# Gated graph convolution with batch norm, residual and layer norm

A Trainium2 kernel in raw Bass, and a series of changes to it. Each change is traced through the code, then its result is given.

The kernel sorts edge records by 128-node source block: the vector engine ranks the edges, the scalar engine stages records, and the Pool queue scatters them into `records`. Meanwhile the tensor engine builds a source table kept in SBUF and a `dst_table` stored in DRAM. A software pipeline then runs 208 groups of four 128-edge tiles: SP loads records into a four-slot ring, Pool gathers rows of `dst_table`, the tensor engine forms `z_ps`, the vector engine adds the gathered rows to give `z`, the scalar and vector engines evaluate the sigmoid and softplus through `neg` and `parts`, and one-hot matmuls sum `message` into `sum_ps`, which the vector engine adds into `agg`. A last phase applies batch norm, the softplus, the residual and layer norm in seven column chunks. The order between engines comes from counting semaphores, and so does most of the order between dependent instructions of one engine.

## The reference

~~~python
import numpy as np
import jax
import jax.numpy as jnp
def _softmax(x, axis=-1):
    return jax.nn.softmax(x, axis=axis)
def _gelu(x):
    return jax.nn.gelu(x, approximate=True)
def _silu(x):
    return jax.nn.silu(x)
def _sigmoid(x):
    return jax.nn.sigmoid(x)
def _layernorm(x, axis=-1, eps=1e-05):
    m = jnp.mean(x, axis=axis, keepdims=True)
    v = jnp.var(x, axis=axis, keepdims=True)
    return (x - m) / jnp.sqrt(v + eps)
def _scatter_add(tgt, idx, src, axis=0):
    return tgt.at[idx].add(src)
def _segment_sum(src, seg, n):
    return jax.ops.segment_sum(src, seg, n)
kernel_name = 'mk_gnn_resnorm_d1_gnn_r8_7d9113'
def setup_inputs(seed: int=0):
    np.random.seed(seed)
    _w = jnp.asarray
    def _rec_inputs():
        import jax
        import jax.numpy as jnp
        _gk = jax.random.key(seed)
        x = -0.000202 + 1 * jax.random.normal(jax.random.fold_in(_gk, 1), (6250, 128), jnp.float32)
        src = jax.random.randint(jax.random.fold_in(_gk, 2), (100000,), 0, 6250, jnp.int32)
        dst = jax.random.randint(jax.random.fold_in(_gk, 3), (100000,), 0, 6250, jnp.int32)
        _o = jnp.argsort(dst, stable=True)
        src = src[_o]
        dst = dst[_o]
        edge_attr_10 = 0.000254407 + 0.99978 * jax.random.normal(jax.random.fold_in(_gk, 11), (100000, 10), jnp.float32)
        return (x, src, dst, edge_attr_10)
    x, src, dst, edge_attr_10 = _rec_inputs()
    def _L0_gnn_setup():
        import jax, jax.numpy as jnp
        import numpy as np
        N_NODES = 6250
        N_EDGES = 100000
        NODE_DIM = 128
        EDGE_DIM = 10
        IN_DIM = 2 * NODE_DIM + EDGE_DIM
        BN_EPS = 1e-05
        key = jax.random.key(seed)
        ks = jax.random.split(key, 8)
        h = jax.random.normal(ks[0], (N_NODES, NODE_DIM), dtype=jnp.float32)
        edge_index = jax.random.randint(ks[1], (2, N_EDGES), 0, N_NODES, dtype=jnp.int64)
        edge_feat = jax.random.normal(ks[2], (N_EDGES, EDGE_DIM), dtype=jnp.float32)
        scale = 1.0 / np.sqrt(IN_DIM)
        gate_w = jax.random.normal(ks[3], (IN_DIM, NODE_DIM), dtype=jnp.float32) * scale
        gate_b = jax.random.normal(ks[4], (NODE_DIM,), dtype=jnp.float32) * scale
        cand_w = jax.random.normal(ks[5], (IN_DIM, NODE_DIM), dtype=jnp.float32) * scale
        cand_b = jax.random.normal(ks[6], (NODE_DIM,), dtype=jnp.float32) * scale
        bn_gamma = jnp.ones((NODE_DIM,), dtype=jnp.float32)
        bn_beta = jnp.zeros((NODE_DIM,), dtype=jnp.float32)
        return {'h': h, 'edge_index': edge_index, 'edge_feat': edge_feat, 'gate_w': gate_w, 'gate_b': gate_b, 'cand_w': cand_w, 'cand_b': cand_b, 'bn_gamma': bn_gamma, 'bn_beta': bn_beta}
    _L0_gnn_all = _L0_gnn_setup()
    _L0_gnn_in = {k: v for k, v in _L0_gnn_all.items() if k in ('gate_w', 'gate_b', 'cand_w', 'cand_b', 'bn_gamma', 'bn_beta')}
    del _L0_gnn_all
    return {'x': x, 'src': src, 'dst': dst, 'edge_attr_10': edge_attr_10, 'L0_gnn_gate_w': _L0_gnn_in['gate_w'], 'L0_gnn_gate_b': _L0_gnn_in['gate_b'], 'L0_gnn_cand_w': _L0_gnn_in['cand_w'], 'L0_gnn_cand_b': _L0_gnn_in['cand_b'], 'L0_gnn_bn_gamma': _L0_gnn_in['bn_gamma'], 'L0_gnn_bn_beta': _L0_gnn_in['bn_beta']}
def reference(x, src, dst, edge_attr_10, L0_gnn_gate_w, L0_gnn_gate_b, L0_gnn_cand_w, L0_gnn_cand_b, L0_gnn_bn_gamma, L0_gnn_bn_beta):
    import jax
    import jax.numpy as jnp
    def _L0_gnn_ref(h, edge_index, edge_feat, gate_w, gate_b, cand_w, cand_b, bn_gamma, bn_beta):
        import jax, jax.numpy as jnp
        import numpy as np
        N_NODES = 6250
        N_EDGES = 100000
        NODE_DIM = 128
        EDGE_DIM = 10
        IN_DIM = 2 * NODE_DIM + EDGE_DIM
        BN_EPS = 1e-05
        src = edge_index[0]
        dst = edge_index[1]
        z = jnp.concatenate([h[src], h[dst], edge_feat], axis=1)
        g = jax.nn.sigmoid(z @ gate_w + gate_b)
        c = jax.nn.softplus(z @ cand_w + cand_b)
        m = g * c
        agg = jax.ops.segment_sum(m, src, num_segments=h.shape[0])
        mean = jnp.mean(agg, axis=0)
        var = jnp.var(agg, axis=0)
        agg_bn = (agg - mean) * jax.lax.rsqrt(var + BN_EPS) * bn_gamma + bn_beta
        return jax.nn.softplus(h + agg_bn)
    edge_index = jnp.stack([src, dst])
    x = _layernorm(x + _L0_gnn_ref(x, edge_index, edge_attr_10, L0_gnn_gate_w, L0_gnn_gate_b, L0_gnn_cand_w, L0_gnn_cand_b, L0_gnn_bn_gamma, L0_gnn_bn_beta), axis=-1)
    return x
_drawn_inputs = setup_inputs
def setup_inputs(seed=0):
    import zlib
    import numpy as np
    out = dict(_drawn_inputs(seed))
    spreads = {'L0_gnn_bn_gamma': (1.0, 0.2), 'L0_gnn_bn_beta': (0.0, 0.1)}
    factors = {'L0_gnn_gate_b': 8.0, 'L0_gnn_cand_b': 8.0}
    for name, (base, spread) in spreads.items():
        noise = np.random.default_rng([zlib.crc32(name.encode()), seed]).standard_normal(out[name].shape)
        drawn = base * np.exp(spread * noise) if base else spread * noise
        out[name] = jnp.asarray(drawn.astype(out[name].dtype))
    for name, factor in factors.items():
        out[name] = (out[name] * factor).astype(out[name].dtype)
    return out
~~~

## The kernel

This version passes the check below.

~~~python
from contextlib import ExitStack
import concourse.bass as bass
from concourse import mybir
P = 128
ALU = mybir.AluOpType
ACT = mybir.ActivationFunctionType
F32 = mybir.dt.float32
BF16 = mybir.dt.bfloat16
I32 = mybir.dt.int32
U32 = mybir.dt.uint32
AX_X = mybir.AxisListType.X
BN_EPS = 1e-5
LN_EPS = 1e-5
def gnn_kernel(nc, x, src, dst, edge_attr, gate_w, gate_b, cand_w, cand_b, gamma, beta, out):
    N, D = x.shape
    E, A = edge_attr.shape
    D2 = 2 * D
    NB = -(-N // P)
    LAST = N - (NB - 1) * P
    assert D == P and NB % 2 == 1 and NB % 7 == 0
    CH = 17
    EP = -(-E // (P * 2 * CH)) * 2 * CH
    TAIL = E - (P - 1) * EP
    assert 0 < TAIL <= EP
    STAGES = EP // CH
    COLS = [(0, 6 * CH), (6 * CH, EP)]
    REC = A + 2
    LO, DST = A, A + 1
    G = 4
    RING = 4
    OHR = 8
    tiles = (E + NB * (P - 1)) // P
    GROUPS = -(-tiles // (G * OHR)) * OHR
    T = GROUPS * G
    ITERS = GROUPS // OHR
    GROWS = G * P
    SPARE = T * P
    assert EP - TAIL <= P
    GH = G.bit_length() - 1
    FILL = 8
    FROWS = T // FILL
    NCH = 7
    CB = NB // NCH
    CW = CB * D
    with ExitStack() as ctx:
        def sb(name, shape, dt=F32):
            return ctx.enter_context(nc.sbuf_tensor(name, shape, dt))
        def psum(name, shape, dt=F32):
            return ctx.enter_context(nc.psum_tensor(name, shape, dt))
        def sem(name):
            return ctx.enter_context(nc.semaphore(name))
        records = nc.dram_tensor("records", [SPARE + GROWS * P // G, REC], F32, kind="Internal").ap()
        dst_table = nc.dram_tensor("dst_table", [NB * P, D2], F32, kind="Internal").ap()
        ident = sb("ident", [P, P])
        below = sb("below", [P, P])
        upto = sb("upto", [P, P])
        ones = sb("ones", [P, P])
        node_iota = sb("node_iota", [P, P])
        tile_iota = sb("tile_iota", [NB, T])
        w_src = sb("w_src", [P, D2])
        w_dst = sb("w_dst", [P, D2])
        w_edge = sb("w_edge", [A + 1, D2])
        gamma_row = sb("gamma_row", [1, D2])
        gb = sb("gb", [P, D2])
        src_i = sb("src_i", [P, EP], I32)
        dst_i = sb("dst_i", [P, EP], I32)
        lo_i = sb("lo_i", [P, EP], I32)
        lo_f = sb("lo_f", [P, EP])
        hi_f = sb("hi_f", [P, EP], BF16)
        eq = sb("eq", [P, EP], mybir.dt.int16)
        eqb = sb("eqb", [P, EP], BF16)
        cum = sb("cum", [P, EP])
        pos = sb("pos", [P, EP])
        row_i = sb("row_i", [P, EP], I32)
        count = sb("count", [P, NB])
        first = sb("first", [P, NB])
        total_f = sb("total_f", [NB, 1])
        total_i = sb("total_i", [NB, 1], I32)
        block_tiles = sb("block_tiles", [NB, 1])
        block_end = sb("block_end", [NB, 1])
        tiles_below = sb("tiles_below", [NB, NB])
        begun = sb("begun", [NB, T])
        tile_block = sb("tile_block", [1, T], I32)
        stage = sb("stage", [P, 2, CH, REC])
        stage_row = sb("stage_row", [P, 2, CH], I32)
        fill = sb("fill", [P, FROWS, REC])
        x_in = sb("x_in", [P, 2, D])
        x_t = sb("x_t", [P, 2, D])
        src_table = sb("src_table", [P, NB * D2])
        dst_out = sb("dst_out", [P, 2, D2])
        shared = sb("shared", [P, EP * A])
        attr = shared[:, :].rearrange("p (t a) -> p t a", a=A)
        rec = sb("rec", [P, RING, G, REC])
        dst_rows = sb("dst_rows", [P, RING, G, D2])
        hot = sb("hot", [P, OHR, G * P])
        hot_t = sb("hot_t", [P, 2, G * P])
        attr_t = sb("attr_t", [A + 1, 2, G * P])
        GW = G * D2
        z = shared[:, 0:2 * GW].rearrange("p (s w) -> p s w", s=2)
        neg = shared[:, 2 * GW:4 * GW].rearrange("p (s w) -> p s w", s=2)
        parts = shared[:, 4 * GW:6 * GW].rearrange("p (s w) -> p s w", s=2)
        message = shared[:, 6 * GW:7 * GW].rearrange("p (s w) -> p s w", s=2)
        assert 7 * GW <= EP * A
        agg = sb("agg", [P, NB * D])
        xs = src_table[:, 0:NB * D]
        sq = src_table[:, NB * D:2 * NB * D]
        mean = sb("mean", [P, D])
        rstd = sb("rstd", [P, D])
        node_mean = sb("node_mean", [P, NB])
        node_rstd = sb("node_rstd", [P, NB])
        z_ps = psum("z_ps", [P, 2, GW])
        hot_ps = psum("hot_ps", [P, G * P])
        attr_ps = psum("attr_ps", [P, G * P])
        sum_ps = psum("sum_ps", [P, 2, G * D])
        S = {}
        def mk(*names):
            for n in names:
                S[n] = sem(n)
            return [S[n] for n in names]
        (src_loaded, dst_loaded, attr_loaded, weights_loaded, consts_ready, seq_done) = mk(
            "src_loaded", "dst_loaded", "attr_loaded", "weights_loaded", "consts_ready", "seq_done")
        (cleared, src_split, counted, ranked, rows_ready, base_ps, base_step) = mk(
            "cleared", "src_split", "counted", "ranked", "rows_ready", "base_ps", "base_step")
        (filled, staged, taken_up, tile_blocks_ready, gb_ps, gb_ready) = mk(
            "filled", "staged", "taken_up", "tile_blocks_ready", "gb_ps", "gb_ready")
        scattered = [sem(f"scattered{i}") for i in range(2)]
        x_loaded = [sem(f"x_loaded{i}") for i in range(2)]
        dst_stored = [sem(f"dst_stored{i}") for i in range(2)]
        (x_turned, x_t_ready, table_ps, table_out) = mk("x_turned", "x_t_ready", "table_ps", "table_out")
        rec_loaded = [sem(f"rec_loaded{i}") for i in range(RING)]
        gathered = [sem(f"gathered{i}") for i in range(RING)]
        (hot_ready, turned, hot_t_ready, z_done, z_added, neg_ready, logs_ready, parts_ready, gate_ready,
         message_ready, summed, agg_added) = mk(
            "hot_ready", "turned", "hot_t_ready", "z_done", "z_added", "neg_ready", "logs_ready", "parts_ready",
            "gate_ready", "message_ready", "summed", "agg_added")
        (xs_loaded, col_sum, mean_ready, centered, squared, sq_sum, var_ready, std_ready, f_neg, f_log, f_y,
         f_sq, f_rstd, f_out, out_stored, nstep) = mk(
            "xs_loaded", "col_sum", "mean_ready", "centered", "squared", "sq_sum", "var_ready", "std_ready", "f_neg",
            "f_log", "f_y", "f_sq", "f_rstd", "f_out", "out_stored", "nstep")
        def after(eng, semaphore, value):
            if not isinstance(value, int) or value > 0:
                eng.wait_ge(semaphore, value)
        def steps(eng, lag, step):
            for u in range(OHR):
                step(0, u)
            with eng.Fori(1, ITERS) as it:
                for u in range(OHR):
                    step(it * OHR, u)
            for u in range(lag):
                step(GROUPS, u)
        def live(base, u, lag):
            return not isinstance(base, int) or 0 <= base + u - lag < GROUPS
        def fills(base, u, lag, inc):
            return base * (inc // RING) + ((u - lag) // RING + 1) * inc
        block = ctx.enter_context(nc.Block())
        @block.sync
        def _(sp):
            sp.wait_ge(cleared, 1)
            sp.dma_start(src_i[0:P - 1, :], src[0:(P - 1) * EP].rearrange("(p t) -> p t", t=EP)).then_inc(src_loaded, 16)
            sp.dma_start(src_i[P - 1:P, 0:TAIL], src[(P - 1) * EP:E].rearrange("(p t) -> p t", p=1)).then_inc(src_loaded, 16)
            def table_block(nb, b, rows=P):
                after(sp, x_turned, nb - 1)
                sp.dma_start(x_in[0:rows, b, :], x[bass.ds(nb * P, rows), :]).then_inc(x_loaded[b], 16)
            def table_store(nb, b):
                sp.wait_ge(table_out, nb * 2 + 2)
                sp.dma_start(dst_table[bass.ds(nb * P, P), :], dst_out[:, b, :]).then_inc(dst_stored[b], 16)
            table_block(0, 0)
            table_block(1, 1)
            sp.wait_ge(cleared, 4)
            sp.dma_start(dst_i[0:P - 1, :], dst[0:(P - 1) * EP].rearrange("(p t) -> p t", t=EP)).then_inc(dst_loaded, 16)
            sp.dma_start(dst_i[P - 1:P, 0:TAIL], dst[(P - 1) * EP:E].rearrange("(p t) -> p t", p=1)).then_inc(dst_loaded, 16)
            sp.dma_start(shared[0:P - 1, :], edge_attr[0:(P - 1) * EP, :].rearrange("(p t) a -> p (t a)", t=EP)).then_inc(attr_loaded, 16)
            sp.dma_start(shared[P - 1:P, 0:TAIL * A], edge_attr[(P - 1) * EP:E, :].rearrange("(p t) a -> p (t a)", p=1)).then_inc(attr_loaded, 16)
            with sp.Fori(0, (NB - 3) // 2) as i:
                table_block(i * 2 + 2, 0)
                table_store(i * 2, 0)
                table_block(i * 2 + 3, 1)
                table_store(i * 2 + 1, 1)
            table_block(NB - 1, 0, LAST)
            table_store(NB - 3, 0)
            table_store(NB - 2, 1)
            table_store(NB - 1, 0)
            for i in range(2):
                sp.wait_ge(scattered[i], 16 * EP // 2)
            rec_in = records[0:SPARE, :].rearrange("(g p j) c -> g p (j c)", p=P, j=G)
            def load_records(base, u):
                g, r = base + u, u % RING
                after(sp, z_added, g - RING + 1)
                sp.dma_start(rec[:, r, :, :].rearrange("p j c -> p (j c)"),
                             rec_in[bass.ds(g, 1)].rearrange("g p w -> (g p) w")).then_inc(rec_loaded[r], 16)
            steps(sp, 0, load_records)
            sp.wait_ge(z_done, GROUPS)
            sp.dma_start(xs[:, 0:(NB - 1) * D].rearrange("p (b d) -> p b d", d=D),
                         x[0:(NB - 1) * P, :].rearrange("(b p) d -> p b d", p=P)).then_inc(xs_loaded, 16)
            sp.dma_start(xs[0:LAST, (NB - 1) * D:NB * D], x[(NB - 1) * P:N, :]).then_inc(xs_loaded, 16)
            for c in range(NCH):
                sp.wait_ge(f_out, c + 1)
                b0, b1 = c * CB, min((c + 1) * CB, NB - 1)
                sp.dma_start(out[b0 * P:b1 * P, :].rearrange("(b p) d -> p b d", p=P),
                             agg[:, b0 * D:b1 * D].rearrange("p (b d) -> p b d", d=D)).then_inc(out_stored, 16)
            sp.dma_start(out[(NB - 1) * P:N, :], agg[0:LAST, (NB - 1) * D:NB * D]).then_inc(out_stored, 16)
            sp.wait_ge(out_stored, 16 * (NCH + 1))
            for b in range(2):
                sp.wait_ge(dst_stored[b], 16 * ((NB + 1 - b) // 2))
        @block.gpsimd
        def _(pool):
            pool.iota(node_iota[:, :], pattern=[[1, P]], base=0, channel_multiplier=0,
                      allow_small_or_imprecise_dtypes=True).then_inc(consts_ready, 1)
            pool.iota(tile_iota[:, :], pattern=[[1, T]], base=0, channel_multiplier=0,
                      allow_small_or_imprecise_dtypes=True).then_inc(consts_ready, 1)
            pool.iota(pos[:, :], pattern=[[1, EP]], base=SPARE - TAIL, channel_multiplier=0,
                      allow_small_or_imprecise_dtypes=True).then_inc(consts_ready, 1)
            pool.memset(ones[:, :], 1.0).then_inc(consts_ready, 1)
            pool.memset(attr_t[:, :, :], 1.0).then_inc(consts_ready, 1)
            pool.wait_ge(consts_ready, 5)
            pool.affine_select(out=ident[:, :], in_=ones[:, :], compare_op=ALU.is_equal, fill=0.0, base=0,
                               pattern=[[-1, P]], channel_multiplier=1).then_inc(consts_ready, 1)
            pool.affine_select(out=below[:, :], in_=ones[:, :], compare_op=ALU.is_gt, fill=0.0, base=0,
                               pattern=[[1, P]], channel_multiplier=-1).then_inc(consts_ready, 1)
            pool.affine_select(out=upto[:, :], in_=ones[:, :], compare_op=ALU.is_ge, fill=0.0, base=0,
                               pattern=[[1, P]], channel_multiplier=-1).then_inc(consts_ready, 1)
            pool.wait_ge(filled, 16 * FILL)
            with pool.Fori(0, STAGES // 2) as i:
                for h in range(2):
                    pool.wait_ge(staged, i * 8 + (h * 4 + 4))
                    pool.sem_inc(taken_up, 1)
                    for c in range(CH):
                        pool.indirect_dma_start(
                            out=records, out_offset=bass.IndirectOffsetOnAxis(ap=stage_row[:, h, c:c + 1], axis=0),
                            in_=stage[:, h, c, :], in_offset=None).then_inc(scattered[h], 16)
            def gather(g, r, it):
                pool.wait_ge(rec_loaded[r], it)
                pool.sem_inc(taken_up, 1)
                for j in range(G):
                    pool.indirect_dma_start(
                        out=dst_rows[:, r, j, :], out_offset=None, in_=dst_table,
                        in_offset=bass.IndirectOffsetOnAxis(ap=rec[:, r, j, DST:DST + 1].bitcast(I32), axis=0),
                    ).then_inc(gathered[r], 16)
            for b in range(2):
                pool.wait_ge(dst_stored[b], 16 * ((NB + 1 - b) // 2))
            with pool.Fori(0, GROUPS // RING) as it:
                for r in range(RING):
                    gather(it * RING + r, r, it * 16 + 16)
        @block.scalar
        def _(act):
            for k, (w, b) in enumerate(((gate_w, gate_b), (cand_w, cand_b))):
                cols = slice(k * D, (k + 1) * D)
                act.dma_start(w_src[:, cols], w[0:D, :]).then_inc(weights_loaded, 16)
                act.dma_start(w_dst[:, cols], w[D:2 * D, :]).then_inc(weights_loaded, 16)
                act.dma_start(w_edge[0:A, cols], w[2 * D:2 * D + A, :]).then_inc(weights_loaded, 16)
                act.dma_start(w_edge[A:A + 1, cols], b.rearrange("(a d) -> a d", a=1)).then_inc(weights_loaded, 16)
            act.dma_start(gamma_row[:, 0:D], gamma.rearrange("(a d) -> a d", a=1)).then_inc(weights_loaded, 16)
            act.dma_start(gamma_row[:, D:D2], beta.rearrange("(a d) -> a d", a=1)).then_inc(weights_loaded, 16)
            act.wait_ge(cleared, 2)
            rec_fill = records[0:SPARE, :].rearrange("(i p r) c -> i p (r c)", p=P, r=FROWS)
            for i in range(FILL):
                act.dma_start(rec_fill[i], fill[:, :, :].rearrange("p r c -> p (r c)")).then_inc(filled, 16)
            def evacuate(nb, b, stored, rows=P):
                act.wait_ge(x_turned, nb + 1)
                nc.scalar.copy(x_t[:, b, 0:rows], hot_ps[:, b * P:b * P + rows]).then_inc(x_t_ready, 1)
                act.wait_ge(table_ps, nb + 1)
                nc.scalar.copy(src_table[:, bass.ds(nb * D2, D2)], z_ps[:, b, 0:D2]).then_inc(table_out, 1)
                after(act, dst_stored[b], stored)
                nc.scalar.copy(dst_out[:, b, :], z_ps[:, b, 512:512 + D2]).then_inc(table_out, 1)
            evacuate(0, 0, 0)
            evacuate(1, 1, 0)
            with act.Fori(1, (NB - 1) // 2) as i:
                evacuate(i * 2, 0, i * 16)
                evacuate(i * 2 + 1, 1, i * 16)
            evacuate(NB - 1, 0, NB // 2 * 16, LAST)
            act.wait_ge(dst_loaded, 32)
            act.wait_ge(attr_loaded, 32)
            def stage_columns(t0, h, i):
                after(act, scattered[h], i * (16 * CH))
                cols = bass.ds(t0, CH)
                nc.scalar.copy(stage[:, h, :, 0:A], attr[:, cols, :]).then_inc(staged, 1)
                nc.scalar.copy(stage[:, h, :, LO:LO + 1].rearrange("p t c -> p (t c)"), lo_f[:, cols]).then_inc(staged, 1)
                nc.scalar.copy(stage[:, h, :, DST:DST + 1].bitcast(I32).rearrange("p t c -> p (t c)"),
                               dst_i[:, cols]).then_inc(staged, 1)
                nc.scalar.copy(stage_row[:, h, :], row_i[:, cols]).then_inc(staged, 1)
            act.wait_ge(rows_ready, 1)
            first_stages = COLS[0][1] // CH
            for k in range(first_stages):
                stage_columns(k * CH, k % 2, k // 2)
            act.wait_ge(rows_ready, 2)
            with act.Fori(first_stages // 2, STAGES // 2) as i:
                for h in range(2):
                    stage_columns(i * (2 * CH) + h * CH, h, i)
            def step(base, u):
                s = base + u
                if live(base, u, 1):
                    act.wait_ge(turned, s)
                    after(act, z_done, s - 2)
                    b = (u - 1) % 2
                    nc.scalar.copy(hot_t[:, b, :], hot_ps[:, :])
                    nc.scalar.copy(attr_t[0:A, b, :], attr_ps[0:A, :]).then_inc(hot_t_ready, 1)
                if live(base, u, 3):
                    b = (u - 3) % 2
                    act.wait_ge(neg_ready, s - 2)
                    nc.scalar.activation(neg[:, b, :], neg[:, b, :], ACT.Exp).then_inc(logs_ready, 1)
                    act.wait_ge(logs_ready, s * 2 - 5)
                    nc.scalar.activation(neg[:, b, :], neg[:, b, :], ACT.Ln, bias=1.0).then_inc(logs_ready, 1)
                if live(base, u, 4):
                    b = (u - 4) % 2
                    act.wait_ge(parts_ready, s - 3)
                    gate = parts[:, b, :].rearrange("p (j d) -> p j d", d=D2)[:, :, 0:D]
                    nc.scalar.activation(gate, gate, ACT.Exp).then_inc(gate_ready, 1)
            steps(act, 4, step)
            for c in range(NCH):
                act.wait_ge(centered, c + 1)
                if c == 0:
                    act.wait_ge(col_sum, 1)
                nc.scalar.activation(sq[:, c * CW:(c + 1) * CW], agg[:, c * CW:(c + 1) * CW], ACT.Square).then_inc(squared, 1)
            act.wait_ge(var_ready, 1)
            nc.scalar.activation(rstd[:, :], rstd[:, :], ACT.Sqrt).then_inc(std_ready, 1)
            for c in range(NCH):
                part = sq[:, c * CW:(c + 1) * CW]
                act.wait_ge(f_neg, c + 1)
                nc.scalar.activation(part, part, ACT.Exp).then_inc(f_log, 1)
                act.wait_ge(f_log, 2 * c + 1)
                nc.scalar.activation(part, part, ACT.Ln, bias=1.0).then_inc(f_log, 1)
            for c in range(NCH):
                part = sq[:, c * CW:(c + 1) * CW]
                act.wait_ge(f_y, c + 1)
                nc.scalar.activation(part, agg[:, c * CW:(c + 1) * CW], ACT.Square).then_inc(f_sq, 1)
            act.wait_ge(f_rstd, 1)
            nc.scalar.activation(node_rstd[:, :], node_rstd[:, :], ACT.Sqrt).then_inc(f_rstd, 1)
        @block.vector
        def _(dve):
            v = nc.vector
            v.memset(src_i[:, :], NB * P).then_inc(cleared, 1)
            v.memset(fill[:, :, :], 0.0).then_inc(nstep, 1)
            dve.wait_ge(nstep, 1)
            v.memset(fill[:, :, LO:LO + 1], -1.0).then_inc(cleared, 1)
            v.memset(dst_i[96:P, TAIL:EP], 0).then_inc(cleared, 1)
            v.memset(shared[96:P, TAIL * A:EP * A], 0.0).then_inc(cleared, 1)
            dve.wait_ge(src_loaded, 32)
            v.tensor_scalar(lo_i[:, :], src_i[:, :], P - 1, None, ALU.bitwise_and).then_inc(src_split, 1)
            v.tensor_scalar(row_i[:, :], src_i[:, :], 7, None, ALU.logical_shift_right).then_inc(src_split, 1)
            dve.wait_ge(src_split, 2)
            v.tensor_copy(lo_f[:, :], lo_i[:, :]).then_inc(src_split, 1)
            v.tensor_copy(hi_f[:, :], row_i[:, :]).then_inc(src_split, 1)
            dve.wait_ge(src_split, 4)
            dve.wait_ge(consts_ready, 8)
            with dve.Fori(0, NB) as b:
                v.tensor_scalar(eqb[:, :], hi_f[:, :], node_iota[:, bass.ds(b, 1)], 0.0, ALU.is_equal, ALU.add,
                                accum_out=count[:, bass.ds(b, 1)]).then_inc(counted, 1)
                dve.wait_ge(counted, b + 1)
            v.memset(agg[:, :], 0.0).then_inc(nstep, 1)
            dve.wait_ge(base_ps, 1)
            v.tensor_scalar(total_f[:, :], attr_ps[0:NB, NB:NB + 1], float(P - 1), None, ALU.add).then_inc(base_step, 1)
            dve.wait_ge(base_step, 1)
            v.tensor_copy(total_i[:, :], total_f[:, :]).then_inc(base_step, 1)
            dve.wait_ge(base_step, 2)
            v.tensor_scalar(total_i[:, :], total_i[:, :], 7, None, ALU.logical_shift_right).then_inc(base_step, 1)
            dve.wait_ge(base_step, 3)
            v.tensor_copy(block_tiles[:, :], total_i[:, :]).then_inc(base_step, 1)
            dve.wait_ge(base_step, 4)
            v.tensor_scalar(tiles_below[:, :], below[0:NB, 0:NB], block_tiles[:, 0:1], None, ALU.mult).then_inc(base_step, 1)
            dve.wait_ge(base_ps, 2)
            v.tensor_scalar(first[:, :], attr_ps[:, 256:256 + NB], float(P), -1.0, ALU.mult, ALU.add).then_inc(base_step, 1)
            v.tensor_copy(block_end[:, :], attr_ps[0:NB, 256 + NB:257 + NB]).then_inc(base_step, 1)
            dve.wait_ge(base_step, 7)
            v.tensor_tensor(first[:, :], first[:, :], attr_ps[:, 0:NB], ALU.add).then_inc(base_step, 1)
            v.tensor_scalar(begun[:, :], tile_iota[:, :], block_end[:, 0:1], None, ALU.is_ge).then_inc(base_step, 1)
            dve.wait_ge(base_step, 9)
            for n, (t0, t1) in enumerate(COLS):
                w = t1 - t0
                with dve.Fori(0, NB) as b:
                    v.tensor_scalar(eq[:, t0:t1], hi_f[:, t0:t1], node_iota[:, bass.ds(b, 1)], None,
                                    ALU.is_equal).then_inc(ranked, 1)
                    dve.wait_ge(ranked, b * 4 + (n * NB * 4 + 1))
                    v.tensor_tensor_scan(cum[:, t0:t1], eq[:, t0:t1], eq[:, t0:t1], first[:, bass.ds(b, 1)],
                                         ALU.add, ALU.bypass).then_inc(ranked, 1)
                    dve.wait_ge(ranked, b * 4 + (n * NB * 4 + 2))
                    v.tensor_scalar(first[:, bass.ds(b, 1)], cum[:, t1 - 1:t1], 0.0, None, ALU.add).then_inc(ranked, 1)
                    v.copy_predicated(pos[:, t0:t1], eq[:, t0:t1], cum[:, t0:t1]).then_inc(ranked, 1)
                    dve.wait_ge(ranked, b * 4 + (n * NB * 4 + 4))
                done = n * 6
                v.tensor_copy(row_i[:, t0:t1], pos[:, t0:t1]).then_inc(nstep, 1)
                dve.wait_ge(nstep, done + 3)
                v.tensor_scalar(src_i[:, t0:t1], row_i[:, t0:t1], P - 1, GH, ALU.bitwise_and, ALU.logical_shift_left).then_inc(nstep, 1)
                v.tensor_scalar(lo_i[:, t0:t1], row_i[:, t0:t1], 7, G - 1, ALU.logical_shift_right, ALU.bitwise_and).then_inc(nstep, 1)
                v.tensor_scalar(row_i[:, t0:t1], row_i[:, t0:t1], 7 + GH, 7 + GH, ALU.logical_shift_right, ALU.logical_shift_left).then_inc(nstep, 1)
                dve.wait_ge(nstep, done + 6)
                v.tensor_tensor(row_i[:, t0:t1], row_i[:, t0:t1], src_i[:, t0:t1], ALU.bitwise_or).then_inc(nstep, 1)
                dve.wait_ge(nstep, done + 7)
                v.tensor_tensor(row_i[:, t0:t1], row_i[:, t0:t1], lo_i[:, t0:t1], ALU.bitwise_or).then_inc(nstep, 1)
                dve.wait_ge(nstep, done + 8)
                dve.sem_inc(rows_ready, 1)
                if n == 0:
                    dve.wait_ge(base_ps, 3)
                    v.tensor_scalar(tile_block[:, :].rearrange("p (k t) -> p k t", k=2), sum_ps[0:1, :, 0:T // 2], float(NB - 1), None, ALU.min).then_inc(tile_blocks_ready, 1)
                    dve.wait_ge(gb_ps, 1)
                    v.tensor_copy(gb[:, :], sum_ps[:, 0, 0:D2]).then_inc(gb_ready, 1)
            def step(base, u):
                s = base + u
                if live(base, u, 3):
                    r, b = (u - 3) % RING, (u - 3) % 2
                    dve.wait_ge(gathered[r], fills(base, u, 3, 16 * G))
                    dve.wait_ge(z_done, s - 2)
                    after(dve, parts_ready, s - 4)
                    v.tensor_tensor(z[:, b, :], z_ps[:, b, :], dst_rows[:, r, :, :].rearrange("p j d -> p (j d)"),
                                    ALU.add).then_inc(z_added, 1)
                    dve.wait_ge(z_added, s - 2)
                    v.scalar_tensor_tensor(out=neg[:, b, :], in0=z[:, b, :], scalar=-1.0, in1=z[:, b, :], op0=ALU.mult, op1=ALU.min).then_inc(neg_ready, 1)
                if live(base, u, 0):
                    r = u % RING
                    dve.wait_ge(rec_loaded[r], fills(base, u, 0, 16))
                    after(dve, summed, s - OHR + 1)
                    v.tensor_tensor(hot[:, u, :].rearrange("p (j n) -> p j n", n=P),
                                    node_iota[:, :].unsqueeze(1).to_broadcast([P, G, P]),
                                    rec[:, r, :, LO:LO + 1].to_broadcast([P, G, P]), ALU.is_equal).then_inc(hot_ready, 1)
                if live(base, u, 4):
                    b = (u - 4) % 2
                    dve.wait_ge(logs_ready, s * 2 - 6)
                    after(dve, message_ready, s - 5)
                    for k, op in enumerate((ALU.min, ALU.max)):
                        def half(a):
                            return a[:, b, :].rearrange("p (j d) -> p j d", d=D2)[:, :, k * D:(k + 1) * D]
                        last = v.scalar_tensor_tensor(out=half(parts), in0=half(z), scalar=0.0, in1=half(neg), op0=op,
                                                      op1=ALU.add if k else ALU.subtract)
                    last.then_inc(parts_ready, 1)
                if live(base, u, 5):
                    b = (u - 5) % 2
                    dve.wait_ge(gate_ready, s - 4)
                    after(dve, summed, s - 6)
                    halves = parts[:, b, :].rearrange("p (j d) -> p j d", d=D2)
                    v.tensor_tensor(message[:, b, :].rearrange("p (j d) -> p j d", d=D), halves[:, :, 0:D],
                                    halves[:, :, D:D2], ALU.mult).then_inc(message_ready, 1)
                if live(base, u, 7):
                    dve.wait_ge(summed, s - 6)
                    for j in range(G):
                        at = nc.vector.value_load(tile_block[0:1, bass.ds((s - 7) * G + j, 1)], min_val=0, max_val=NB - 1)
                        after(dve, agg_added, (s - 7) * G + j)
                        part = agg[:, bass.ds(at * D, D)]
                        v.tensor_tensor(part, part, sum_ps[:, (u - 7) % 2, j * D:(j + 1) * D], ALU.add).then_inc(agg_added, 1)
            steps(dve, 7, step)
            dve.wait_ge(agg_added, T)
            base = 14
            dve.wait_ge(col_sum, 1)
            v.tensor_reduce(mean[:, :], sum_ps[:, 0, :].rearrange("p (c f) -> p f c", f=D), AX_X, ALU.add).then_inc(nstep, 1)
            dve.wait_ge(nstep, base + 1)
            v.tensor_scalar(mean[:, :], mean[:, :], 1.0 / N, None, ALU.mult).then_inc(mean_ready, 1)
            dve.wait_ge(mean_ready, 1)
            def blocks(a, c, w=CB):
                return a[:, c * CW:(c + 1) * CW].rearrange("p (b d) -> p b d", d=D)
            def every_block(a):
                return a.unsqueeze(1).to_broadcast([P, CB, D])
            for c in range(NCH):
                v.tensor_tensor(blocks(agg, c), blocks(agg, c), every_block(mean[:, :]), ALU.subtract).then_inc(centered, 1)
            dve.wait_ge(sq_sum, 1)
            v.tensor_reduce(rstd[:, :], sum_ps[:, 1, :].rearrange("p (c f) -> p f c", f=D), AX_X, ALU.add).then_inc(nstep, 1)
            dve.wait_ge(nstep, base + 2)
            v.tensor_scalar(rstd[:, :], rstd[:, :], 1.0 / N, BN_EPS, ALU.mult, ALU.add).then_inc(var_ready, 1)
            dve.wait_ge(std_ready, 1)
            v.reciprocal(rstd[:, :], rstd[:, :]).then_inc(nstep, 1)
            dve.wait_ge(nstep, base + 3)
            dve.wait_ge(gb_ready, 1)
            v.tensor_tensor(rstd[:, :], rstd[:, :], gb[:, 0:D], ALU.mult).then_inc(nstep, 1)
            dve.wait_ge(nstep, base + 4)
            dve.wait_ge(xs_loaded, 32)
            dve.wait_ge(squared, NCH)
            n = base + 4
            for c in range(NCH):
                a, xb = blocks(agg, c), blocks(xs, c)
                v.tensor_tensor(a, a, every_block(rstd[:, :]), ALU.mult).then_inc(nstep, 1)
                n += 1
                dve.wait_ge(nstep, n)
                v.tensor_tensor(a, a, every_block(gb[:, D:D2]), ALU.add).then_inc(nstep, 1)
                n += 1
                dve.wait_ge(nstep, n)
                v.tensor_tensor(a, a, xb, ALU.add).then_inc(nstep, 1)
                n += 1
                dve.wait_ge(nstep, n)
                t = agg[:, c * CW:(c + 1) * CW]
                v.scalar_tensor_tensor(out=sq[:, c * CW:(c + 1) * CW], in0=t, scalar=-1.0, in1=t, op0=ALU.mult,
                                       op1=ALU.min).then_inc(f_neg, 1)
            for c in range(NCH):
                a, xb, l = blocks(agg, c), blocks(xs, c), blocks(sq, c)
                mb = node_mean[:, c * CB:(c + 1) * CB]
                dve.wait_ge(f_log, 2 * c + 2)
                v.scalar_tensor_tensor(out=a, in0=a, scalar=0.0, in1=l, op0=ALU.max, op1=ALU.add).then_inc(nstep, 1)
                n += 1
                dve.wait_ge(nstep, n)
                v.tensor_tensor(a, a, xb, ALU.add).then_inc(nstep, 1)
                n += 1
                dve.wait_ge(nstep, n)
                v.tensor_reduce(mb, a, AX_X, ALU.add).then_inc(nstep, 1)
                n += 1
                dve.wait_ge(nstep, n)
                v.tensor_scalar(mb, mb, 1.0 / D, None, ALU.mult).then_inc(nstep, 1)
                n += 1
                dve.wait_ge(nstep, n)
                v.tensor_tensor(a, a, mb.unsqueeze(2).to_broadcast([P, CB, D]), ALU.subtract).then_inc(f_y, 1)
            for c in range(NCH):
                dve.wait_ge(f_sq, c + 1)
                v.tensor_reduce(node_rstd[:, c * CB:(c + 1) * CB], blocks(sq, c), AX_X, ALU.add).then_inc(nstep, 1)
                n += 1
            dve.wait_ge(nstep, n)
            v.tensor_scalar(node_rstd[:, :], node_rstd[:, :], 1.0 / D, LN_EPS, ALU.mult, ALU.add).then_inc(f_rstd, 1)
            dve.wait_ge(f_rstd, 2)
            v.reciprocal(node_rstd[:, :], node_rstd[:, :]).then_inc(nstep, 1)
            n += 1
            dve.wait_ge(nstep, n)
            for c in range(NCH):
                rb = node_rstd[:, c * CB:(c + 1) * CB]
                v.tensor_tensor(blocks(agg, c), blocks(agg, c), rb.unsqueeze(2).to_broadcast([P, CB, D]),
                                ALU.mult).then_inc(f_out, 1)
        @block.tensor
        def _(pe):
            def tables(nb, b, loads, rows=P):
                pe.wait_ge(x_loaded[b], loads)
                after(pe, x_t_ready, nb - 1)
                pe.transpose(hot_ps[:, b * P:b * P + rows], x_in[0:rows, b, :], ident[0:rows, 0:rows]).then_inc(x_turned, 1)
                pe.wait_ge(x_t_ready, nb + 1)
                after(pe, table_out, nb * 2 - 2)
                pe.matmul(z_ps[:, b, 0:D2], x_t[:, b, :], w_src[:, :], start=True, stop=True)
                pe.matmul(z_ps[:, b, 512:512 + D2], x_t[:, b, :], w_dst[:, :], start=True, stop=True).then_inc(table_ps, 1)
            pe.wait_ge(consts_ready, 8)
            pe.wait_ge(weights_loaded, 160)
            tables(0, 0, 16)
            tables(1, 1, 16)
            with pe.Fori(1, NB // 4) as i:
                tables(i * 2, 0, i * 16 + 16)
                tables(i * 2 + 1, 1, i * 16 + 16)
            pe.wait_ge(counted, NB)
            pe.matmul(attr_ps[:, 0:NB], below[:, :], count[:, :], start=True, stop=True)
            pe.matmul(attr_ps[0:NB, NB:NB + 1], count[:, :], ones[:, 0:1], start=True, stop=True).then_inc(base_ps, 1)
            pe.wait_ge(base_step, 5)
            pe.matmul(attr_ps[:, 256:256 + NB], ones[0:NB, :], tiles_below[:, :], start=True, stop=True)
            pe.matmul(attr_ps[0:NB, 256 + NB:257 + NB], upto[0:NB, 0:NB], block_tiles[:, :], start=True, stop=True).then_inc(base_ps, 1)
            pe.wait_ge(base_step, 9)
            for k in range(2):
                mm = pe.matmul(sum_ps[0:1, k, 0:T // 2], ones[0:NB, 0:1], begun[:, k * (T // 2):(k + 1) * (T // 2)],
                               start=True, stop=True)
            mm.then_inc(base_ps, 1)
            with pe.Fori(NB // 4, (NB - 1) // 2) as i:
                tables(i * 2, 0, i * 16 + 16)
                tables(i * 2 + 1, 1, i * 16 + 16)
            tables(NB - 1, 0, 16 * (NB // 2 + 1), LAST)
            pe.wait_ge(tile_blocks_ready, 1)
            pe.matmul(sum_ps[:, 0, 0:D2], ones[0:1, :], gamma_row[:, :], start=True, stop=True).then_inc(gb_ps, 1)
            pe.wait_ge(gb_ready, 1)
            pe.wait_ge(table_out, 2 * NB)
            def step(base, u):
                s = base + u
                if live(base, u, 1):
                    pe.wait_ge(hot_ready, s)
                    after(pe, hot_t_ready, s - 1)
                    for j in range(G):
                        pe.transpose(hot_ps[:, j * P:(j + 1) * P], hot[:, (u - 1) % OHR, j * P:(j + 1) * P], ident[:, :])
                        mm = pe.transpose(attr_ps[0:A, j * P:(j + 1) * P], rec[:, (u - 1) % RING, j, 0:A], ident[:, :])
                    mm.then_inc(turned, 1)
                if live(base, u, 2):
                    b = (u - 2) % 2
                    pe.wait_ge(hot_t_ready, s - 1)
                    after(pe, z_added, s - 3)
                    for j in range(G):
                        at = nc.tensor.value_load(tile_block[0:1, bass.ds((s - 2) * G + j, 1)], min_val=0, max_val=NB - 1)
                        to = z_ps[:, b, j * D2:(j + 1) * D2]
                        pe.matmul(to, attr_t[:, b, j * P:(j + 1) * P], w_edge[:, :], start=True, stop=False)
                        mm = pe.matmul(to, hot_t[:, b, j * P:(j + 1) * P], src_table[:, bass.ds(at * D2, D2)],
                                       start=False, stop=True)
                    mm.then_inc(z_done, 1)
                if live(base, u, 6):
                    pe.wait_ge(message_ready, s - 5)
                    after(pe, agg_added, (s - 7) * G)
                    o, b = (u - 6) % OHR, (u - 6) % 2
                    for j in range(G):
                        mm = pe.matmul(sum_ps[:, b, j * D:(j + 1) * D], hot[:, o, j * P:(j + 1) * P],
                                       message[:, b, j * D:(j + 1) * D], start=True, stop=True)
                    mm.then_inc(summed, 1)
            steps(pe, 6, step)
            def node_sums(a, to):
                full = (NB - 1) // G
                for c in range(full):
                    pe.matmul(to, ones[:, :], a[:, c * G * D:(c + 1) * G * D], start=(c == 0), stop=False)
                assert NB - 1 == full * G
                return pe.matmul(to[:, 0:D], ones[0:LAST, :], a[0:LAST, (NB - 1) * D:NB * D], start=False, stop=True)
            pe.wait_ge(agg_added, T)
            node_sums(agg, sum_ps[:, 0, :]).then_inc(col_sum, 1)
            pe.wait_ge(squared, NCH)
            node_sums(sq, sum_ps[:, 1, :]).then_inc(sq_sum, 1)
_INS = ['x', 'src', 'dst', 'edge_attr_10', 'L0_gnn_gate_w', 'L0_gnn_gate_b', 'L0_gnn_cand_w', 'L0_gnn_cand_b',
        'L0_gnn_bn_gamma', 'L0_gnn_bn_beta']
def kernel(**inputs):
    import numpy as _np
    import concourse.bacc as _bacc
    from concourse import mybir as _mybir
    from concourse.bass_utils import run_bass_kernel_spmd as _run
    nc = _bacc.Bacc("TRN2", target_bir_lowering=False, num_devices=1)
    arrays, args = {}, []
    for name in _INS:
        a = _np.ascontiguousarray(inputs[name])
        arrays[f"in_{name}_dram"] = a
        args.append(nc.dram_tensor(f"in_{name}_dram", a.shape, _mybir.dt.from_np(a.dtype), kind="ExternalInput").ap())
    shape = tuple(inputs['x'].shape)
    args.append(nc.dram_tensor("out_0_dram", shape, _mybir.dt.float32, kind="ExternalOutput").ap())
    gnn_kernel(nc, *args)
    r = _run(nc, [arrays], core_ids=[0])
    return r.results[0]["out_0_dram"]
~~~

## The check

Each version is built for the chip and then run in the instruction-level simulator with its race detector on. The run must end, and the outputs must be finite and agree with the reference within bounds. A version can fail by a data race (a PSUM bank conflict among them), a semaphore race, a deadlock, NaN or inf, wrong values, a read of memory that it has not written, or a refusal by the build. The simulator fills memory that was never written with NaN and refuses most reads of bytes that still belong to an earlier tile.

## Change 1, to the kernel above

~~~diff
--- before.py
+++ after.py
@@ -129,9 +129,9 @@
         (x_turned, x_t_ready, table_ps, table_out) = mk("x_turned", "x_t_ready", "table_ps", "table_out")
         rec_loaded = [sem(f"rec_loaded{i}") for i in range(RING)]
         gathered = [sem(f"gathered{i}") for i in range(RING)]
-        (hot_ready, turned, hot_t_ready, z_done, z_added, neg_ready, logs_ready, parts_ready, gate_ready,
+        (hot_ready, turned, hot_t_ready, z_done, z_added, logs_ready, parts_ready, gate_ready,
          message_ready, summed, agg_added) = mk(
-            "hot_ready", "turned", "hot_t_ready", "z_done", "z_added", "neg_ready", "logs_ready", "parts_ready",
+            "hot_ready", "turned", "hot_t_ready", "z_done", "z_added", "logs_ready", "parts_ready",
             "gate_ready", "message_ready", "summed", "agg_added")
         (xs_loaded, col_sum, mean_ready, centered, squared, sq_sum, var_ready, std_ready, f_neg, f_log, f_y,
          f_sq, f_rstd, f_out, out_stored, nstep) = mk(
@@ -286,6 +286,7 @@
             with act.Fori(first_stages // 2, STAGES // 2) as i:
                 for h in range(2):
                     stage_columns(i * (2 * CH) + h * CH, h, i)
+            nc.scalar.preload_act_table_set("natural_log_exp_and_others")
             def step(base, u):
                 s = base + u
                 if live(base, u, 1):
@@ -296,9 +297,12 @@
                     nc.scalar.copy(attr_t[0:A, b, :], attr_ps[0:A, :]).then_inc(hot_t_ready, 1)
                 if live(base, u, 3):
                     b = (u - 3) % 2
-                    act.wait_ge(neg_ready, s - 2)
-                    nc.scalar.activation(neg[:, b, :], neg[:, b, :], ACT.Exp).then_inc(logs_ready, 1)
-                    act.wait_ge(logs_ready, s * 2 - 5)
+                    act.wait_ge(z_added, s - 2)
+                    after(act, parts_ready, s - 4)
+                    nc.scalar.activation(neg[:, b, :], z[:, b, :], ACT.Abs).then_inc(logs_ready, 1)
+                    act.wait_ge(logs_ready, s * 3 - 8)
+                    nc.scalar.activation(neg[:, b, :], neg[:, b, :], ACT.Exp, scale=-1.0).then_inc(logs_ready, 1)
+                    act.wait_ge(logs_ready, s * 3 - 7)
                     nc.scalar.activation(neg[:, b, :], neg[:, b, :], ACT.Ln, bias=1.0).then_inc(logs_ready, 1)
                 if live(base, u, 4):
                     b = (u - 4) % 2
@@ -313,6 +317,7 @@
                 nc.scalar.activation(sq[:, c * CW:(c + 1) * CW], agg[:, c * CW:(c + 1) * CW], ACT.Square).then_inc(squared, 1)
             act.wait_ge(var_ready, 1)
             nc.scalar.activation(rstd[:, :], rstd[:, :], ACT.Sqrt).then_inc(std_ready, 1)
+            nc.scalar.preload_act_table_set("natural_log_exp_and_others")
             for c in range(NCH):
                 part = sq[:, c * CW:(c + 1) * CW]
                 act.wait_ge(f_neg, c + 1)
@@ -402,8 +407,6 @@
                     after(dve, parts_ready, s - 4)
                     v.tensor_tensor(z[:, b, :], z_ps[:, b, :], dst_rows[:, r, :, :].rearrange("p j d -> p (j d)"),
                                     ALU.add).then_inc(z_added, 1)
-                    dve.wait_ge(z_added, s - 2)
-                    v.scalar_tensor_tensor(out=neg[:, b, :], in0=z[:, b, :], scalar=-1.0, in1=z[:, b, :], op0=ALU.mult, op1=ALU.min).then_inc(neg_ready, 1)
                 if live(base, u, 0):
                     r = u % RING
                     dve.wait_ge(rec_loaded[r], fills(base, u, 0, 16))
@@ -413,7 +416,7 @@
                                     rec[:, r, :, LO:LO + 1].to_broadcast([P, G, P]), ALU.is_equal).then_inc(hot_ready, 1)
                 if live(base, u, 4):
                     b = (u - 4) % 2
-                    dve.wait_ge(logs_ready, s * 2 - 6)
+                    dve.wait_ge(logs_ready, s * 3 - 9)
                     after(dve, message_ready, s - 5)
                     for k, op in enumerate((ALU.min, ALU.max)):
                         def half(a):
~~~

The change computes the absolute value of `z` on the scalar engine into `neg`, drops `neg_ready`, increments `logs_ready` three times per group, and adds two activation-table preloads. Two things are to be checked: whether each `logs_ready` threshold names the completion its waiter needs, and whether `Abs` writes a half of `neg` only after the `parts` instructions of two groups earlier have read it.

For group g the scalar engine's block runs at s = g + 3 and the vector engine's `parts` block at s = g + 4. `Abs`, `Exp` and `Ln` each add one to `logs_ready` from one strict FIFO queue, taking it to 3g + 1, 3g + 2 and 3g + 3. `s * 3 - 8` is 3g + 1, the `Abs`; `s * 3 - 7` is 3g + 2, the `Exp`; `s * 3 - 9` at s = g + 4 is 3g + 3, the `Ln`. Each threshold names the completion its waiter needs. The last also covers the `z` half that `parts` reads, since `Abs` waited for `z_added` at g + 1. The add that rewrites this half for group g + 2 waits for `parts_ready` at g + 1, so it follows `Abs` too.

Groups g and g - 2 share a half of `neg`. `parts_ready` rises once per group, on the second of the two `parts` instructions, and `after(act, parts_ready, s - 4)` asks for g - 1, which counts groups 0 to g - 2. Both reads therefore precede `Abs`.

`Exp` with `scale=-1.0` on |z| gives exp(-|z|), the value that `Exp` gave on `min(-z, z)`. The preloads touch no buffer and no semaphore.

Verdict: it passes the check.

Result: the version passed the check.

## Change 2, on top of change 1

~~~diff
--- before.py
+++ after.py
@@ -416,7 +416,7 @@
                                     rec[:, r, :, LO:LO + 1].to_broadcast([P, G, P]), ALU.is_equal).then_inc(hot_ready, 1)
                 if live(base, u, 4):
                     b = (u - 4) % 2
-                    dve.wait_ge(logs_ready, s * 3 - 9)
+                    dve.wait_ge(logs_ready, s * 2 - 6)
                     after(dve, message_ready, s - 5)
                     for k, op in enumerate((ALU.min, ALU.max)):
                         def half(a):
~~~

The change sets the vector engine's `logs_ready` threshold before the `parts` instructions to `s * 2 - 6` in place of `s * 3 - 9`. Two things are to be checked: whether reaching that threshold implies that the group's `Ln` into `neg` has completed, and whether `parts_ready` still tells the scalar engine that a half of `neg` has been read before `Abs` rewrites it.

In the version it starts from, the scalar engine increments `logs_ready` three times per group: `Abs` of group g brings it to 3g + 1, `Exp` to 3g + 2 and `Ln` to 3g + 3. The `parts` block handles group g at s = g + 4, where `s * 2 - 6` equals 2g + 2. For group 0 that is 2, the count left by `Exp`; `Ln` would bring 3. The wait is therefore satisfied while `Ln` is still rewriting `neg[:, 0, :]` in place. The first `parts` instruction, with `ALU.min` and `ALU.subtract`, then reads that half of `shared` unordered against the `Ln` write. Group 1 fares worse, since 4 is only its `Abs`.

`parts_ready` still rises once per group after both reads, and `after(act, parts_ready, s - 4)` at s = g + 3 asks for g - 1, covering group g - 2. That direction holds.

The read after write does not: a data race at the first group. A chip could feed exp(-|z|) into the gate in place of ln(1 + exp(-|z|)).

Verdict: it fails with a data race.

Result: the version failed with a data race.

~~~text
RaceCondition: Single-core race (core 0)
READ(shared) without proper synchronization with prior op WRITE(shared) which is Activation instruction #358, but this READ is only synchronized with Activation instructions through #357.
Prior Instruction I-612 : ACT Activation wait:S[logs_ready]>=2 out=[dt.float32@shared_set+2048:[[7820, 128], [1, 1024]]] in=[dt.float32@shared_set+2048:[[7820, 128], [1, 1024]], 1, 1, 0] func=ActivationFunctionType.Ln  update:S[logs_ready]++1
[cut]
~~~

## Change 3, to the kernel above

~~~diff
--- before.py
+++ after.py
@@ -373,7 +373,7 @@
                     v.tensor_tensor_scan(cum[:, t0:t1], eq[:, t0:t1], eq[:, t0:t1], first[:, bass.ds(b, 1)],
                                          ALU.add, ALU.bypass).then_inc(ranked, 1)
                     dve.wait_ge(ranked, b * 4 + (n * NB * 4 + 2))
-                    v.tensor_scalar(first[:, bass.ds(b, 1)], cum[:, t1 - 1:t1], 0.0, None, ALU.add).then_inc(ranked, 1)
+                    v.tensor_copy(first[:, bass.ds(b, 1)], cum[:, t1 - 1:t1]).then_inc(ranked, 1)
                     v.copy_predicated(pos[:, t0:t1], eq[:, t0:t1], cum[:, t0:t1]).then_inc(ranked, 1)
                     dve.wait_ge(ranked, b * 4 + (n * NB * 4 + 4))
                 done = n * 6
@@ -414,7 +414,6 @@
                 if live(base, u, 4):
                     b = (u - 4) % 2
                     dve.wait_ge(logs_ready, s * 2 - 6)
-                    after(dve, message_ready, s - 5)
                     for k, op in enumerate((ALU.min, ALU.max)):
                         def half(a):
                             return a[:, b, :].rearrange("p (j d) -> p j d", d=D2)[:, :, k * D:(k + 1) * D]
~~~

The change carries the last column of `cum` into `first` by `tensor_copy` instead of adding zero, and removes the `message_ready` wait before the `parts` instructions. Two things are to be checked: whether `first` receives the same value before the next pass over `COLS` reads it, and whether a half of `parts` is rewritten only after the earlier `message` multiply has read it.

The first pass over `COLS` covers columns 0 to 101, so the carried element is column 101 of `cum`. `cum` and `first` are both float32, so a copy stores what adding 0.0 stores. The copy follows the `ranked` wait that covers the scan, and it still supplies one of four `ranked` increments per block. The wait on `b * 4 + (n * NB * 4 + 4)` covers it: with 49 blocks the first pass ends at 196, before any scan of the second pass reads `first`.

`parts` of group g, at s = g + 4, overwrites the half that the `message` multiply of group g - 2 read at s = g + 3 on the same engine. Between them stand the `z` add of group g + 1 and `dve.wait_ge(z_added, s - 2)`, which waits for that add. The Trainium skill's PSUM page states that VectorE's queue is strict FIFO, so the completed add lies behind the multiply.

For group 207 no `z` add is live at s = 211. There the `agg_added` waits at s = 210 cover `agg` adds queued after the multiply.

Verdict: it passes the check.

Result: the version passed the check.

## Change 4, on top of change 1

~~~diff
--- before.py
+++ after.py
@@ -129,9 +129,9 @@
         (x_turned, x_t_ready, table_ps, table_out) = mk("x_turned", "x_t_ready", "table_ps", "table_out")
         rec_loaded = [sem(f"rec_loaded{i}") for i in range(RING)]
         gathered = [sem(f"gathered{i}") for i in range(RING)]
-        (hot_ready, turned, hot_t_ready, z_done, z_added, logs_ready, parts_ready, gate_ready,
+        (hot_ready, turned, hot_t_ready, z_done, z_added, neg_ready, logs_ready, parts_ready, gate_ready,
          message_ready, summed, agg_added) = mk(
-            "hot_ready", "turned", "hot_t_ready", "z_done", "z_added", "logs_ready", "parts_ready",
+            "hot_ready", "turned", "hot_t_ready", "z_done", "z_added", "neg_ready", "logs_ready", "parts_ready",
             "gate_ready", "message_ready", "summed", "agg_added")
         (xs_loaded, col_sum, mean_ready, centered, squared, sq_sum, var_ready, std_ready, f_neg, f_log, f_y,
          f_sq, f_rstd, f_out, out_stored, nstep) = mk(
@@ -407,6 +407,8 @@
                     after(dve, parts_ready, s - 4)
                     v.tensor_tensor(z[:, b, :], z_ps[:, b, :], dst_rows[:, r, :, :].rearrange("p j d -> p (j d)"),
                                     ALU.add).then_inc(z_added, 1)
+                    dve.wait_ge(z_added, s - 2)
+                    v.scalar_tensor_tensor(out=neg[:, b, :], in0=z[:, b, :], scalar=-1.0, in1=z[:, b, :], op0=ALU.mult, op1=ALU.min).then_inc(neg_ready, 1)
                 if live(base, u, 0):
                     r = u % RING
                     dve.wait_ge(rec_loaded[r], fills(base, u, 0, 16))
~~~

The change restores the `neg_ready` semaphore and the vector engine's `scalar_tensor_tensor` into `neg`, while the scalar engine keeps its `Abs`, `Exp` and `Ln` there. Two things are to be checked: whether `z_added` guarantees a complete half of `z` to both engines that read it, and whether the vector engine's write to `neg` is ordered against the scalar engine's accesses of that half.

The add that writes `z[:, b, :]` increments `z_added` on completion. For group g, at s = g + 3, both the restored `dve.wait_ge(z_added, s - 2)` and the scalar engine's `act.wait_ge(z_added, s - 2)` ask for g + 1, which that add supplies. Both engines read a complete half of `z`.

The same count releases two writers of one half. The vector engine's `scalar_tensor_tensor` writes -|z| into `neg[:, b, :]`, and the scalar engine's `Abs` writes |z| there. The only other wait ahead of `Abs` in the scalar engine's block for the group is on `parts_ready`, which concerns group g - 2. `neg_ready` is incremented by the vector engine, but no line waits on it.

For group 0, at s = 3, `z_added` reaches 1, both engines proceed, and the two writes to `neg[:, 0, :]` in `shared` have no order. That is a data race at the first group. A chip would be harmed as well: if -|z| lands after `Abs`, then `Exp` with `scale=-1.0` computes exp(|z|).

Verdict: it fails with a data race.

Result: the version failed with a data race.

~~~text
RaceCondition: Single-core race (core 0)
WRITE(shared) without proper synchronization with prior op WRITE(shared) which is DVE instruction #479, but this WRITE is only synchronized with DVE instructions through #478.
Prior Instruction I-1081 : DVE TensorScalarPtr wait:S[z_added]>=1 out=[dt.float32@shared_set+2048:[[7820, 128], [1, 1024]]] in=[dt.float32@shared_set:[[7820, 128], [1, 1024]], -1, dt.float32@shared_set:[[7820, 128], [1, 1024]]] op0=AluOpType.mult reverse0=False op1=AluOpType.min reverse1=False apply_transpose=False is_tensor_scalar_addr=False is_scalar_tensor_tensor=True is_tensor_tensor_scan=False negate_second_output=False  update:S[neg_ready]++1
[cut]
~~~

## Change 5, to the kernel above

~~~diff
--- before.py
+++ after.py
@@ -236,8 +236,6 @@
                         out=dst_rows[:, r, j, :], out_offset=None, in_=dst_table,
                         in_offset=bass.IndirectOffsetOnAxis(ap=rec[:, r, j, DST:DST + 1].bitcast(I32), axis=0),
                     ).then_inc(gathered[r], 16)
-            for b in range(2):
-                pool.wait_ge(dst_stored[b], 16 * ((NB + 1 - b) // 2))
             with pool.Fori(0, GROUPS // RING) as it:
                 for r in range(RING):
                     gather(it * RING + r, r, it * 16 + 16)
~~~

The change removes the Pool queue's two waits on `dst_stored` ahead of the loop that calls `gather`. Two things are to be checked: whether every store into `dst_table`, including those of the last `table_store` calls, has completed before an indirect DMA reads the table, and whether `rec_loaded[r]` guarantees that the indices in `rec` have landed before `gather` uses them.

SP issues 49 stores through `table_store`: 25 count on `dst_stored[0]` and 24 on `dst_stored[1]`. The waits in `evacuate` reach 384 and 368, which leaves blocks 48 and 47 uncovered. Both of these stores are issued on the SP queue ahead of every `load_records`. A store and a record load each span 128 partitions.

The Trainium skill's DMA page states that such a copy uses all 16 SDMA engines, and that each engine's semaphore increment is a strongly ordered write, landing only after every earlier write from that engine. A full `rec_loaded[r]` therefore means that the table stores have landed on all 16 engines, and `gather` waits for it before its indirect DMAs.

Slot r receives one load per four groups, 16 counts each, and `gather` waits for `it * 16 + 16`. The load of group g first waits for `z_added` at g - 3, so group g - 4 has been gathered and consumed. One load is in flight per semaphore, and the full count means its indices are in `rec`.

Verdict: it passes the check.

Result: the version passed the check.

## Change 6, to the kernel above

~~~diff
--- before.py
+++ after.py
@@ -345,7 +345,6 @@
             with dve.Fori(0, NB) as b:
                 v.tensor_scalar(eqb[:, :], hi_f[:, :], node_iota[:, bass.ds(b, 1)], 0.0, ALU.is_equal, ALU.add,
                                 accum_out=count[:, bass.ds(b, 1)]).then_inc(counted, 1)
-                dve.wait_ge(counted, b + 1)
             v.memset(agg[:, :], 0.0).then_inc(nstep, 1)
             dve.wait_ge(base_ps, 1)
             v.tensor_scalar(total_f[:, :], attr_ps[0:NB, NB:NB + 1], float(P - 1), None, ALU.add).then_inc(base_step, 1)
~~~

The change removes the vector engine's wait on `counted` after each block's comparison, so successive iterations of that loop issue without it. Two things are to be checked: whether successive writes of `eqb` by the vector engine are ordered without a semaphore, and whether `counted` reaching `NB` guarantees to the tensor engine that every column of `count` has been written.

Each of the 49 iterations writes the whole of `eqb`, 782 columns on 128 partitions, from the same vector instruction. Ahead of the loop the engine waits for `src_split` at 4 and `consts_ready` at 8, which covers the producers of `hi_f` and `node_iota`. Inside the loop no wait remains. When iteration 1 writes `eqb`, nothing the engine has waited on covers the write of iteration 0.

The Trainium skill's VectorE page states that the drain between two vector operations is a start-to-start gap and not a data-visibility fence. Queue order alone therefore does not separate the two writes, and the race detector meets an unordered pair on `eqb` in the second iteration. No line reads `eqb`, so the order of these writes decides no result; it is the check's rule that is broken.

For `count`, each iteration writes its own column and adds one to `counted`. `pe.wait_ge(counted, NB)` needs all 49 increments, so the tensor engine does see every column. The data race on `eqb` decides.

Verdict: it fails with a data race.

Result: the version failed with a data race.

~~~text
RaceCondition: Single-core race (core 0)
WRITE(eqb) without proper synchronization with prior op WRITE(eqb) which is DVE instruction #10, but this WRITE is only synchronized with DVE instructions through #9.
Prior Instruction I-901 : DVE TensorScalarPtr out=[dt.bfloat16@eqb_set:[[782, 128], [1, 782]], dt.float32@count_set:R[DVE_tmp_899][[49, 128], [1, 1]]] in=[dt.bfloat16@hi_f_set:[[782, 128], [1, 782]], dt.float32@node_iota_set:R[DVE_tmp_902][[128, 128], [1, 1]], 0] op0=AluOpType.is_equal reverse0=False op1=AluOpType.add reverse1=False apply_transpose=False is_tensor_scalar_addr=False is_scalar_tensor_tensor=False is_tensor_tensor_scan=False negate_second_output=False  update:S[counted]++1
[cut]
~~~
